# A change to a kernel

A Trainium2 kernel in raw Bass. Each change is traced through the code before it is run; then its result is given, and at the end why.

## The inputs

From the reference program:

~~~python
kernel_name = 'mk_lm_tower_d2_tok_ids1024_r4_1f51e0'
~~~

The reference program's inputs, by name, type and shape:

~~~text
x: int32 [64, 256]
L0_tok_consts: float32 [8]
L0_tok_W: float32 [256, 56]
L0_tok_b: float32 [256]
L0_ffn_w_gate: float32 [768, 256]
L0_ffn_w_up: float32 [768, 256]
L0_ffn_w_down: float32 [256, 768]
L1_attn_Wq: float32 [256, 256]
L1_attn_Wk: float32 [256, 256]
L1_attn_Wv: float32 [256, 256]
L1_attn_Wo: float32 [256, 256]
L1_attn_w_score: float32 [16]
L1_ffn_W_r: float32 [256, 256]
L1_ffn_W_k: float32 [256, 256]
L1_ffn_W_v: float32 [256, 256]
L1_ffn_mu_r: float32 [256]
L1_ffn_mu_k: float32 [256]
~~~

## The kernel

This version passes the check below. Parts that the changes do not touch are left out, as marked.

~~~python
from contextlib import ExitStack
import numpy as np
import concourse.bass as bass
from concourse import mybir
ALU = mybir.AluOpType
ACT = mybir.ActivationFunctionType
AX = mybir.AxisListType
F32 = mybir.dt.float32
F16 = mybir.dt.float16
BF16 = mybir.dt.bfloat16
I32 = mybir.dt.int32
I16 = mybir.dt.int16
# ... lines 13 to 22 left out
TOPK = 64
# ... lines 24 to 33 left out
    def plus(self, k):
        return At(self.off + k, self.j, self.trips)
# ... lines 36 to 55 left out
def over_batches(eng, body, first, last, counters=()):
# ... lines 57 to 62 left out
    trips = (NB - first - last) // 2
# ... lines 64 to 70 left out
    for n in range(NB - last, NB):
# ... lines 72 to 344 left out
def attn0_phase(nc, sem, G):
    with ExitStack() as own:
# ... lines 347 to 374 left out
        with nc.Block() as block:
# ... lines 376 to 414 left out
            def _(pe):
# ... lines 416 to 442 left out
                def scores(at, g):
                    wait(pe, S["qk_ready"], at.count(G4, g + 1))
                    for pr in range(2):
                        n = 2 * g + pr
                        wait(pe, S["exp_ready"], at.count(PR, n - 1))
                        for part, (k0, q0, q1, o0) in enumerate(((0, 0, T, 0), (P, P, T, T))):
                            for h in range(2):
                                r = slice(64 * h, 64 * h + 64)
                                mm(psS[:, 2 * pr + h, o0:o0 + q1 - q0], qk[r, g % 2, 2 + pr, k0:k0 + P],
                                   qk[r, g % 2, pr, q0:q1], start=part == 0, stop=False, skip_group_check=True)
                        for h in range(2):
                            ins = mm(psS[:, 2 * pr + h, :].rearrange("p (b q) -> p b q", q=T)[:, :, 0:P],
                                     G.identb[:], G.causal[:].unsqueeze(1).broadcast_to([P, 2, P]),
                                     start=False, stop=True, skip_group_check=True)
                        ins.then_inc(S["scored"], 1)
# ... lines 458 to 490 left out
                def body(at):
                    has_next = at.j is not None or at.off + 1 < NB
                    has_last = at.j is not None or at.off > 0
                    if has_last:
                        values(at.plus(-1), 3)
                    turned(at, 1)
                    scores(at, 0)
                    if has_last:
# ... lines 499 to 502 left out
                    scores(at, 1)
                    values(at, 0)
                    turned(at, 3)
                    scores(at, 2)
# ... lines 507 to 509 left out
                    scores(at, 3)
# ... lines 511 to 514 left out
                    if has_next:
# ... lines 516 to 528 left out
            def _(act):
# ... lines 530 to 549 left out
                def exps(at, g):
                    for pr in range(2):
                        n = 2 * g + pr
                        wait(act, S["scored"], at.count(PR, n + 1))
                        wait(act, S["valued"], at.count(G4, g - 1))
                        a.activation(e[:, n % 4], psS[:, 2 * pr:2 * pr + 2, 0:384], ACT.Exp,
                                     scale=ATT_SCALE).then_inc(S["exp_ready"], 1)
# ... lines 557 to 564 left out
                def body(at):
                    has_next = at.j is not None or at.off + 1 < NB
# ... lines 567 to 569 left out
                    exps(at, 0)
# ... lines 571 to 573 left out
                    exps(at, 1)
                    if has_next:
                        high(at.plus(1))
                    qk_copied(at, 3)
                    exps(at, 2)
                    if at.j is not None or at.off > 1:
                        xT_copied(at.plus(-2))
                    exps(at, 3)
# ... lines 582 to 584 left out
                    if has_next:
# ... lines 586 to 598 left out
            def _(dve):
# ... lines 600 to 639 left out
                def body(at):
                    last, this, nxt, second = at.plus(-1), at, at.plus(1), at.plus(2)
                    has_this = at.j is not None or at.off < NB
                    has_next = at.j is not None or at.off + 1 < NB
                    has_second = at.j is not None or at.off + 2 < NB
                    has_last = at.j is not None or at.off > 0
                    if has_next:
                        norm0(nxt)
                    if has_last:
                        added(last, 1)
                    if has_next:
                        parts(nxt)
                    if has_last:
                        wait(dve, S["h1_ready"], last.count(1, 1))
                        norm.moments(steps, v, 0, h1[:, last.slot])
                    if has_second:
                        wait(dve, S["h0_ready"], second.count(1, 1))
                        norm.moments(steps, v, 1, h0[:, second.slot])
                    if has_last or has_second:
                        norm.roots(steps, v, 0 if has_last else 1, 2 if has_second else 1)
                    if has_last:
                        norm1(last)
                    if has_this:
                        added(this, 0)
                    if has_last:
                        x2_largest(last)
# ... lines 666 to 964 left out
def down_phase(nc, sem, G):
    with ExitStack() as own:
# ... lines 967 to 994 left out
        with nc.Block() as block:
# ... lines 996 to 1031 left out
            def _(pe):
# ... lines 1033 to 1074 left out
                def body(at):
                    has_last = at.j is not None or at.off > 0
                    down(at)
                    if has_last:
# ... lines 1079 to 1081 left out
                    if has_last:
# ... lines 1083 to 1089 left out
            def _(act):
# ... lines 1091 to 1114 left out
                def body(at):
                    has_last = at.j is not None or at.off > 0
                    if has_last:
# ... lines 1118 to 1120 left out
                    if has_last:
# ... lines 1122 to 1124 left out
                    if has_last:
# ... lines 1126 to 1134 left out
            def _(dve):
# ... lines 1136 to 1153 left out
                def residual(at):
                    u = at.slot
                    wait(dve, S["summed"], at.count(1, 1))
                    dve.wait_ge(S[f"h1_in{u}"], at.half(16, 16))
                    wait(dve, S[f"h2_out{u}"], at.half(16))
                    v.scalar_tensor_tensor(h2[:, u], psD[:, u], unscale[:, 1:2], h1[:, u], ALU.mult, ALU.add).then_inc(S["h2_ready"], 1)
                    wait(dve, S["h2_ready"], at.count(1, 1))
                    wait(dve, S["x3_turned"], at.count(1))
                    norm.moments(steps, v, 0, h2[:, u])
                    norm.roots(steps, v, 0, 1)
                    norm.apply(v, 0, h2[:, u], [x3[:, kt, :] for kt in range(KT)]).then_inc(S["x3_ready"], 1)
                    wait(dve, S["x3_ready"], at.count(1, 1))
# ... lines 1166 to 1181 left out
                def body(at):
                    residual(at)
# ... lines 1184 to 1243 left out
def attn1_phase(nc, sem, G, out):
    with ExitStack() as own:
# ... lines 1246 to 1271 left out
        psA = own.enter_context(nc.psum_tensor("bps_gather", [P, 2, 512], F32))
# ... lines 1273 to 1277 left out
        S = {n: sem("b_" + n) for n in (
# ... lines 1279 to 1281 left out
            "x4_turned", "xp_ready", "mix_ready", "xm_ready", "r_summed", "th_ready", "kk_summed", "kr_ready", "ka_ready",
            "rv_summed", "rv_ready", "res_ready", "out0", "out1", "dve_step", "dve_waited", "init")}
        with nc.Block() as block:
# ... lines 1285 to 1311 left out
            def _(pe):
# ... lines 1313 to 1337 left out
                def scores(at, n):
                    u, hg, kt = at.slot, n // 2, n % 2
                    if n == 0:
                        pe.wait_ge(S[f"q_in{u}"], at.half(16, 16))
                    if n < 2:
                        wait(pe, S["kbd_ready"], at.count(2, n + 1))
                    else:
                        wait(pe, S["d_ready"], at.count(4, n - 1))
                    mm(psA[:, kt], qT[:, u, hg, kt * P:(kt + 1) * P], kbd[:, u, hg], start=True,
                       stop=True).then_inc(S["s_summed"], 1)
                def exps_turned(at, c):
                    wait(pe, S["p_ready"], at.count(4, 2 * (c // 2) + 2))
                    wait(pe, S["e_ready"], at.count(4, c - 1))
                    for i in range(2):
                        for kt in range(KT):
                            s = 2 * c + i
                            ins = turn(psE[:, c % 2, i * T + kt * P:i * T + (kt + 1) * P],
                                       pn[:, at.slot, kt, s * P:(s + 1) * P], G.ident[:])
                    ins.then_inc(S["p_turned"], 1)
                def values(at, half):
                    wait(pe, S["e_ready"], at.count(4, 2 * half + 2))
                    wait(pe, S["oT_ready"], at.count(2, half))
                    for i in range(4):
                        s = 4 * half + i
                        ins = mm(psO[64 * (i % 2):64 * (i % 2) + 64, i // 2, :], vv[:, at.slot, s].rearrange("p h d -> p (h d)"),
                                 e[:, s], start=True, stop=True)
                    ins.then_inc(S["valued"], 1)
                def back(at, half):
                    wait(pe, S["oT_ready"], at.count(2, half + 1))
                    if half == 1:
                        wait(pe, S["an_used"], at.count(2, 1))
                    else:
                        wait(pe, S["h3_ready"], at.count(1))
                    for i in range(2):
                        for kt in range(KT):
                            ins = turn(psM[:, kt, i * P:(i + 1) * P], oT[:, 2 * half + i, kt * P:(kt + 1) * P], G.ident[:])
                    ins.then_inc(S["back_turned"], 1)
                def attention_turned(at):
                    wait(pe, S["an_used"], at.count(2, 2))
                    wait(pe, S["an_ready"], at.count(1, 1))
                    for dh in range(DH):
                        for kt in range(KT):
                            ins = turn(psM[:, dh, kt * P:(kt + 1) * P],
                                       an[:, kt, 8 * dh:8 * dh + 8].rearrange("p h d -> p (h d)"), G.ident[:])
                    ins.then_inc(S["an_turned"], 1)
                def attention_out(at):
                    wait(pe, S["aT_ready"], at.count(1, 1))
                    for kt in range(KT):
                        for dh in range(DH):
                            ins = mm(psM[:, kt], aT[:, dh, kt * P:(kt + 1) * P], G.woT[:, dh, :], start=dh == 0, stop=dh == 1)
                    ins.then_inc(S["o_summed"], 1)
                def x4_turned(at):
                    wait(pe, S["x4_ready"], at.count(1, 1))
                    wait(pe, S["rv_ready"], at.count(1))
                    for dh in range(DH):
                        for kt in range(KT):
                            ins = turn(psF[:, dh, kt * P:(kt + 1) * P], x4[:, kt, dh * P:(dh + 1) * P], G.ident[:])
                    ins.then_inc(S["x4_turned"], 1)
                def receptance(at):
                    wait(pe, S["xm_ready"], at.count(2, 1))
                    for kt in range(KT):
                        for dh in range(DH):
                            ins = mm(psF[:, kt], xm[:, 0, dh, kt * P:(kt + 1) * P], G.wrT[:, dh, :], start=dh == 0, stop=dh == 1)
                    ins.then_inc(S["r_summed"], 1)
                def keys(at):
                    wait(pe, S["xm_ready"], at.count(2, 2))
                    wait(pe, S["th_ready"], at.count(1, 1))
                    for o in range(DH):
                        for dh in range(DH):
                            ins = mm(psF[:, o], G.wk2T[:, dh, o * P:(o + 1) * P], xm[:, 1, dh, :], start=dh == 0, stop=dh == 1)
                    ins.then_inc(S["kk_summed"], 1)
                def mixed(at):
                    wait(pe, S["ka_ready"], at.count(1, 1))
                    for kt in range(KT):
                        for dh in range(DH):
                            ins = mm(psF[:, kt], ka[:, dh, kt * P:(kt + 1) * P], G.wv2T[:, dh, :], start=dh == 0, stop=dh == 1)
                    ins.then_inc(S["rv_summed"], 1)
                def body(at):
                    last, this, nxt = at.plus(-1), at, at.plus(1)
                    if at.j is not None:
                        has_last = has_this = has_next = True
                    else:
                        has_last, has_this, has_next = at.off > 0, at.off < NB, at.off + 1 < NB
                    has_second = at.j is not None or at.off + 2 < NB
                    if has_next:
                        scores(nxt, 0)
                    if has_this:
                        exps_turned(this, 0)
                    if has_next:
                        scores(nxt, 1)
                    if has_this:
                        exps_turned(this, 1)
                        exps_turned(this, 2)
                        values(this, 0)
                        exps_turned(this, 3)
                    if has_last:
                        x4_turned(last)
                    if has_next:
                        scores(nxt, 2)
                    if has_this:
                        back(this, 0)
                        values(this, 1)
                    if has_next:
                        gather_values(nxt)
                        scores(nxt, 3)
                    if has_this:
                        back(this, 1)
                    if has_last:
                        receptance(last)
                    if has_second:
                        gather_keys(at.plus(2), 0)
                    if has_this:
                        attention_turned(this)
                    if has_last:
                        keys(last)
                    if has_second:
                        gather_keys(at.plus(2), 1)
                    if has_this:
                        attention_out(this)
                    if has_last:
                        mixed(last)
                gather_keys(At(0), 0)
                gather_keys(At(0), 1)
                for n in range(4):
                    scores(At(0), n)
                gather_values(At(0))
                gather_keys(At(1), 0)
                gather_keys(At(1), 1)
                over_batches(pe, body, 4, 2)
                body(At(NB))
            @block.scalar
            def _(act):
                a = nc.scalar
                def kept_values(at):
                    u = at.slot
                    wait(act, S["v_summed"], at.count(1, 1))
                    wait(act, S["valued"], at.count(2, -2))
                    src = psV[:, 0:D].rearrange("p (s h d) -> p s h d", s=8, h=2)
                    a.copy(vv[0:64, u, :, 0, 0:HD], src[0:64, :, 0])
                    a.copy(vv[64:128, u, :, 1, 0:HD], src[64:128, :, 1]).then_inc(S["vv_ready"], 1)
                def exps(at, n):
                    wait(act, S["d_ready"], at.count(4, n + 1))
                    p = pn[:, at.slot, n % 2, (n // 2) * 8 * TOPK:(n // 2 + 1) * 8 * TOPK]
                    a.activation(p, p, ACT.Exp, scale=ATT_SCALE).then_inc(S["p_ready"], 1)
                def exps_copied(at, c):
                    wait(act, S["p_turned"], at.count(4, c + 1))
                    wait(act, S["valued"], at.count(2, c // 2 - 1))
                    a.copy(e[:, 2 * c:2 * c + 2].rearrange("p s q -> p (s q)"), psE[:, c % 2]).then_inc(S["e_ready"], 1)
                def oT_copied(at, half):
                    wait(act, S["valued"], at.count(2, half + 1))
                    wait(act, S["back_turned"], at.count(2, half - 1))
                    a.copy(oT[:, 2 * half:2 * half + 2], psO[:]).then_inc(S["oT_ready"], 1)
                def attention_copied(at):
                    wait(act, S["an_turned"], at.count(1, 1))
                    wait(act, S["o_summed"], at.count(1))
                    a.copy(aT[:], psM[:]).then_inc(S["aT_ready"], 1)
                def x4_copied(at):
                    wait(act, S["x4_turned"], at.count(1, 1))
                    wait(act, S["xm_ready"], at.count(2))
                    wait(act, S["mix_ready"], at.count(1))
                    a.copy(xp[:, :, 1:T + 1], psF[:]).then_inc(S["xp_ready"], 1)
                    wait(act, S["xp_ready"], at.count(1, 1))
                    for i, mu in enumerate((G.mu_r1, G.mu_k1)):
                        for dh in range(DH):
                            ins = a.activation(mix[:, i, dh], xp[:, dh, 0:T], ACT.Copy, scale=mu[:, dh:dh + 1])
                    ins.then_inc(S["mix_ready"], 1)
                def squashed(at):
                    wait(act, S["r_summed"], at.count(1, 1))
                    wait(act, S["rv_ready"], at.count(1))
                    a.activation(th[:], psF[:], ACT.Tanh, scale=0.5).then_inc(S["th_ready"], 1)
                def rectified(at):
                    wait(act, S["kk_summed"], at.count(1, 1))
                    wait(act, S["ka_ready"], at.count(1))
                    a.activation(kr[:], psF[:], ACT.Relu).then_inc(S["kr_ready"], 1)
                def body(at):
                    last, this, nxt = at.plus(-1), at, at.plus(1)
                    if at.j is not None:
                        has_last = has_this = has_next = True
                    else:
                        has_last, has_this, has_next = at.off > 0, at.off < NB, at.off + 1 < NB
                    if has_this:
                        exps_copied(this, 0)
                        exps_copied(this, 1)
                    if has_next:
                        exps(nxt, 0)
                    if has_this:
                        exps_copied(this, 2)
                        oT_copied(this, 0)
                        exps_copied(this, 3)
                    if has_last:
                        x4_copied(last)
                    if has_next:
                        exps(nxt, 1)
                    if has_this:
                        oT_copied(this, 1)
                    if has_next:
                        kept_values(nxt)
                        exps(nxt, 2)
                    if has_last:
                        squashed(last)
                    if has_this:
                        attention_copied(this)
                    if has_last:
                        rectified(last)
                    if has_next:
                        exps(nxt, 3)
                act.wait_ge(S["init"], 1)
                for n in range(4):
                    exps(At(0), n)
                kept_values(At(0))
                over_batches(act, body, 4, 2)
                body(At(NB))
            @block.gpsimd
            def _(pool):
                g = nc.gpsimd
                def body(at):
                    wait(pool, S["kr_ready"], at.count(1, 1))
                    wait(pool, S["rv_summed"], at.count(1))
                    g.tensor_tensor(ka[:], kr[:], kr[:], ALU.mult).then_inc(S["ka_ready"], 1)
                    wait(pool, S["rv_ready"], at.count(1, 1))
                    wait(pool, S[f"out{at.slot}"], at.half(32))
                    g.tensor_tensor(res[:, at.slot], rv[:], h3[:, at.slot], ALU.add).then_inc(S["res_ready"], 1)
                over_batches(pool, body, 3, 1)
            @block.vector
            def _(dve):
                v = nc.vector
                steps = Steps(dve, S["dve_step"], S["dve_waited"])
                def select(at):
                    wait(dve, S["v_summed"], at.count(1, -1))
                    for kt in range(KT):
                        cols = at.count(H)
                        ranks = G.rank[:, kt, bass.ds(cols, H)] if at.j is not None else G.rank[:, kt, cols:cols + H]
                        ins = v.tensor_tensor(sel[:, at.slot, kt], ranks.unsqueeze(2).broadcast_to([P, H, TOPK]),
                                              G.slots[:].unsqueeze(1).broadcast_to([P, H, TOPK]), ALU.is_equal)
                    ins.then_inc(S["sel_ready"], 1)
                def kept_keys(at, hg):
                    wait(dve, S["k_summed"], at.count(2, hg + 1))
                    wait(dve, S["s_summed"], at.count(4, -4))
                    v.tensor_tensor(kbd[:, at.slot, hg], psA[:, hg], flat(G.own_head[:]), ALU.mult).then_inc(S["kbd_ready"], 1)
                def less_largest(at, n):
                    hg, kt = n // 2, n % 2
                    wait(dve, S["s_summed"], at.count(4, n + 1))
                    wait(dve, S["d_ready"], at.count(4, n))
                    scores = psA[:, kt].rearrange("p (h j) -> p h j", j=TOPK)
                    largest = mx[:, kt, 8 * hg:8 * hg + 8]
                    v.tensor_reduce(largest, scores, AX.X, ALU.max).then_inc(S["mx_ready"], 1)
                    wait(dve, S["mx_ready"], at.count(4, n + 1))
                    wait(dve, S["p_turned"], at.count(4, -4))
                    v.tensor_tensor(pn[:, at.slot, kt].rearrange("p (h j) -> p h j", j=TOPK)[:, 8 * hg:8 * hg + 8], scores,
                                    largest.unsqueeze(2).broadcast_to([P, 8, TOPK]), ALU.subtract).then_inc(S["d_ready"], 1)
                def normalised(at, half):
                    wait(dve, S["back_turned"], at.count(2, half + 1))
                    wait(dve, S["an_turned"], at.count(1))
                    heads = psM[:].rearrange("p k (h d) -> p k h d", d=32)
                    hs = slice(8 * half, 8 * half + 8)
                    steps.after(v.reciprocal(rec[:, :, hs], heads[:, :, :, HD]))
                    v.tensor_tensor(an[:, :, hs], heads[:, :, :, 0:HD],
                                    rec[:, :, hs].unsqueeze(3).broadcast_to([P, KT, 8, HD]), ALU.mult).then_inc(S["an_used"], 1)
                    if half == 1:
                        wait(dve, S["an_used"], at.count(2, 2))
                        v.tensor_copy(rec[:, :, 0:1], rec[:, :, 1:2]).then_inc(S["an_ready"], 1)
                        wait(dve, S["an_ready"], at.count(1, 1))
                def residual(at):
                    u = at.slot
                    wait(dve, S["o_summed"], at.count(1, 1))
                    dve.wait_ge(S[f"h2_in{u}"], at.half(16, 16))
                    wait(dve, S["res_ready"], at.count(1, -1))
                    v.tensor_tensor(h3[:, u], psM[:], h2[:, u], ALU.add).then_inc(S["h3_ready"], 1)
                def norm3(at):
                    u = at.slot
                    wait(dve, S["h3_ready"], at.count(1, 1))
                    wait(dve, S["x4_turned"], at.count(1))
                    norm.moments(steps, v, 0, h3[:, u])
                    norm.roots(steps, v, 0, 1)
                    norm.apply(v, 0, h3[:, u], [x4[:, kt, :] for kt in range(KT)]).then_inc(S["x4_ready"], 1)
                    wait(dve, S["x4_ready"], at.count(1, 1))
                def mixes(at):
                    wait(dve, S["mix_ready"], at.count(1, 1))
                    wait(dve, S["kk_summed"], at.count(1))
                    for i, mu in enumerate((G.mu_r, G.mu_k)):
                        for dh in range(DH):
                            ins = v.scalar_tensor_tensor(xm[:, i, dh], xp[:, dh, 1:T + 1], mu[:, dh:dh + 1], mix[:, i, dh],
                                                         ALU.mult, ALU.add)
                        ins.then_inc(S["xm_ready"], 1)
                def finished(at):
                    wait(dve, S["rv_summed"], at.count(1, 1))
                    wait(dve, S["res_ready"], at.count(1))
                    v.scalar_tensor_tensor(rv[:], th[:], 1.0, psF[:], ALU.add, ALU.mult).then_inc(S["rv_ready"], 1)
                def body(at):
                    last, this, nxt = at.plus(-1), at, at.plus(1)
                    if at.j is not None:
                        has_last = has_this = has_next = True
                    else:
                        has_last, has_this, has_next = at.off > 0, at.off < NB, at.off + 1 < NB
                    has_second = at.j is not None or at.off + 2 < NB
                    if has_next:
                        less_largest(nxt, 0)
                        less_largest(nxt, 1)
                    if has_last:
                        mixes(last)
                    if has_next:
# ... lines 1639 to 1646 stand in the diff
                        normalised(this, 1)
# ... lines 1648 to 1653 stand in the diff
                        finished(last)
                    if has_this:
                        norm3(this)
                steps.after(v.memset(vv[:], 0.0))
                v.memset(vv[0:64].rearrange("p u s h d -> p (u s) h d")[:, :, 0, HD:HD + 1], 1.0)
                v.memset(vv[64:128].rearrange("p u s h d -> p (u s) h d")[:, :, 1, HD:HD + 1], 1.0)
                v.memset(xp[:, :, 0:1], 0.0).then_inc(S["init"], 1)
                select(At(0))
                kept_keys(At(0), 0)
                kept_keys(At(0), 1)
                for n in range(4):
                    less_largest(At(0), n)
                select(At(1))
                kept_keys(At(1), 0)
                kept_keys(At(1), 1)
                over_batches(dve, body, 4, 2, [steps])
                body(At(NB))
def tower(nc, x, tok_consts, tok_w, tok_b, w_gate, w_up, w_down, wq, wk, wv, wo, w_score, w_r, w_k, w_v, mu_r, mu_k, out):
    with ExitStack() as ctx:
        def sb(name, shape, dt=F32):
            return ctx.enter_context(nc.sbuf_tensor(name, shape, dt))
        def scratch(name, shape, dt=F32):
            return nc.dram_tensor(name, shape, dt, kind="Internal").ap()
        class G:
            pass
        G.ident, G.ident16, G.identb = sb("ident", [P, P]), sb("ident16", [P, P], F16), sb("identb", [P, P], BF16)
        G.causal = sb("causal", [P, P], BF16)
        G.own_head = sb("own_head", [P, 8, TOPK])
        G.slots = sb("slots", [P, TOPK])
        G.w_score = sb("w_score", [P, HD])
        G.mu_r, G.mu_k, G.mu_r1, G.mu_k1 = (sb(n, [P, DH]) for n in ("mu_r", "mu_k", "mu_r1", "mu_k1"))
        G.tok_wT = sb("tok_wT", [RAW + 1, D])
        G.l1_wT = [sb(f"{n}T", [P, DH, D]) for n in ("wq", "wk", "wv", "wo", "w_r", "w_k", "w_v")]
        G.wqT, G.wkT, G.wvT, G.woT, G.wrT, G.wk2T, G.wv2T = G.l1_wT
        G.ffn_wT = [(sb(f"{n}_hi", s, F16), sb(f"{n}_lo", s, F16))
                    for n, s in (("w_gateT", [P, DH, FF]), ("w_upT", [P, DH, FF]), ("w_downT", [P, FT, D]))]
        G.w_unscale = sb("w_unscale", [P, 3])
        G.scale = sb("scale", [P, 15])
        G.scale_x = G.scale
        G.rank = sb("rank", [P, KT, NB * H])
        G.feats = scratch("feats_dram", [NB, P, KT * 64])
        G.h1 = scratch("h1_dram", [NB, P, KT * D])
        G.xT = scratch("xT_dram", [NB, P, DH * T])
        G.xhl = scratch("xhl_dram", [NB, P, 2 * DH * T], F16)
        G.gate = scratch("gate_dram", [NB, P, FT * T])
        G.gs = scratch("gated_dram", [NB, P, FT * T])
        G.prod = scratch("prod_dram", [NB, P, FT * T])
        G.h2 = scratch("h2_dram", [NB, P, KT * D])
        G.qT = scratch("qT_dram", [NB, P, DH * T])
        G.kv = scratch("kv_dram", [NB, P, KT * 3 * 2 * D], BF16)
        G.sc = scratch("key_scores_dram", [NB, H, T])
        def phase(build, *args):
            taken = []
            def own_sem(name):
                taken.append(nc.alloc_semaphore(name=name))
                return taken[-1]
            build(nc, own_sem, G, *args)
            nc.clear_and_free_semaphores(taken)
            nc.all_engine_barrier()
        phase(setup_phase, x, tok_consts, tok_w, tok_b, (w_gate, w_up, w_down), (wq, wk, wv, wo, w_r, w_k, w_v),
              mu_r, mu_k, w_score)
        phase(attn0_phase)
        phase(gate_phase)
        phase(silu_phase)
        phase(prod_phase)
        phase(down_phase)
        phase(topk_phase)
        phase(attn1_phase, out)
_INS = ["x", "L0_tok_consts", "L0_tok_W", "L0_tok_b", "L0_ffn_w_gate", "L0_ffn_w_up", "L0_ffn_w_down", "L1_attn_Wq",
        "L1_attn_Wk", "L1_attn_Wv", "L1_attn_Wo", "L1_attn_w_score", "L1_ffn_W_r", "L1_ffn_W_k", "L1_ffn_W_v",
        "L1_ffn_mu_r", "L1_ffn_mu_k"]
def kernel(**inputs):
    import numpy as _np
    import concourse.bacc as _bacc
    from concourse import mybir as _mybir
    from concourse.bass_utils import run_bass_kernel_spmd as _run
    nc = _bacc.Bacc("TRN2", target_bir_lowering=False, num_devices=1)
    arrays, args = {}, []
    for name in _INS:
        a = _np.ascontiguousarray(inputs[name])
        arrays[f"in_{name}"] = a
        args.append(nc.dram_tensor(f"in_{name}", a.shape, _mybir.dt.from_np(a.dtype), kind="ExternalInput").ap())
    args.append(nc.dram_tensor("out_0", (NB, T, D), F32, kind="ExternalOutput").ap())
    tower(nc, *args)
    return _run(nc, [arrays], core_ids=[0]).results[0]["out_0"]
~~~

## The check

Each version is built for the chip and then run in the instruction-level simulator with its race detector on. The run must end, and the outputs must be finite and agree with the reference within bounds. A version can fail by a data race, a semaphore race, a deadlock, NaN or inf, wrong values, a read of memory that it has not written, or a refusal by the build. The simulator fills memory that was never written with NaN and refuses most reads of bytes that still belong to an earlier tile. The race detector takes semaphore waits and drains, with what follows from them, as order. Queue order serves between TensorE's matmuls and transposes, except in the row-tile case below; on another engine it does not order a compute instruction's write after an earlier compute instruction's read, whatever the distance. It also counts as data races, when nothing orders them, two engines on one PSUM bank and 32-partition quadrant, reads included; two matmuls from different row tiles of one tiling mode into one bank and quadrant; and two Pool instructions in which different Q7 cores both read or both write the same 16 partitions, the cores being counted from each operand's start partition. A wait on an engine's compute instruction covers its earlier compute instructions. Most reads of SBUF or PSUM bytes last written under another tensor's name are refused, padding included.

## Change 1, to the kernel above

~~~diff
--- before.py
+++ after.py
@@ -1639,8 +1639,6 @@
                         less_largest(nxt, 2)
                     if has_this:
                         normalised(this, 0)
-                    if has_second:
-                        select(at.plus(2))
                     if has_next:
                         less_largest(nxt, 3)
                     if has_this:
@@ -1648,6 +1646,7 @@
                     if has_second:
                         kept_keys(at.plus(2), 0)
                         kept_keys(at.plus(2), 1)
+                        select(at.plus(2))
                     if has_this:
                         residual(this)
                     if has_last:
~~~

### Trace

1. The hunks, in order.
 - Hunk 1 removes `if has_second: select(at.plus(2))` from between `normalised(this, 0)` and `less_largest(nxt, 3)` in the vector body of `attn1_phase`. It touches `sel[:, slot]`, reads `G.rank` and `G.slots`, waits on `v_summed` and increments `sel_ready`.
 - Hunk 2 adds the same call after `kept_keys(at.plus(2), 0)` and `kept_keys(at.plus(2), 1)`, under the same `has_second`. Those calls wait on `k_summed` and `s_summed`, read `psA[:, 0]` and `psA[:, 1]`, write `kbd` and increment `kbd_ready`.

2. Counts. `at.count(H)` is used as the column offset of a batch, and `count(4, n + 1)` as a per-batch total, so `count(m, k)` is m times the batch number plus k. `select` does one increment of `sel_ready` per batch, on its last instruction. The count per batch is unchanged by the move, so no total is lost. Only the position in the vector stream changes.

3. Operands. The `tensor_tensor` with `ALU.is_equal` over `sel[:, at.slot, kt]` is the same instruction with the same operands, and its column range from `at.plus(2)` is under the same guard. No shape, space or legality question opens.

4. Is the reuse of the `sel` slot still covered? `wait(dve, S["v_summed"], at.count(1, -1))` for batch 2 asks for 1, which is the value gather of batch 0, the previous batch of that slot by two-slot rotation. The prologue's `gather_values(At(0))` supplies it. In body(1), `select(3)` asks for 2, supplied by `gather_values(nxt)` of body(0). A later position makes this wait no weaker, and the wait line closes the overwrite question for the value gather.

5. Vector prologue. The order is `select(At(0))`, `kept_keys(At(0), 0)`, `kept_keys(At(0), 1)`, four `less_largest`, `select(At(1))`, `kept_keys(At(1), 0)`, `kept_keys(At(1), 1)`. In each pair the selection precedes the keys. On entry to body(0), `sel_ready` has been raised to 2.

6. Body(0), vector side, after the change. `has_second` is true for batch 2. `kept_keys(2, 0)` begins with `wait(dve, S["k_summed"], at.count(2, hg + 1))`, which asks for 2*2+1 = 5. The vector queue executes in order, so `select(2)`, the third increment of `sel_ready`, cannot start until this wait passes.

7. Who raises `k_summed` to 5? The tensor prologue calls `gather_keys` for batches 0 and 1, two halves each, giving 4. The fifth increment belongs to `gather_keys(at.plus(2), 0)` in body(0). Its body is in the left-out lines before `scores`. The printed lines fix its role: `kept_keys` takes `psA[:, hg]`, a 512-wide bank of 8 heads by `TOPK` = 64, the tensor is named `bps_gather`, and `sel` is a one-hot `[P, H, TOPK]` made by comparing `rank` with `slots`. The gather of kept keys therefore needs `sel` of its own batch as operand. Does it wait for `sel_ready`? The wait is not printed; but the reader on the tensor engine needs order against the vector write, and `sel_ready` is the signal that `select` raises for it. For batch 2 that means `sel_ready` at 3.

8. Could something else release the tensor engine? At body(0), `sel_ready` is 2 and only the vector stream calls `select`. The vector stream stands at `k_summed` >= 5, and the tensor stream stands at `gather_keys(2, 0)` with `k_summed` at 4. Each waits for the other. The cycle is closed on the first body and does not depend on timing.

9. Could the tensor engine be stuck earlier? Before `gather_keys(2, 0)` it needs `back(this, 1)`, which waits on `an_used` of `normalised(this, 0)`. That call precedes `less_largest(nxt, 3)` and is still ahead of the block. `scores(nxt, 3)` waits on `d_ready` from `less_largest(nxt, 1)`. So both engines reach the points of steps 6 and 7.

10. The remaining case is a tensor gather with no such wait. The gather of batch 2 would then read `sel` slot 0 before `select(2)` wrote it. The passing version would also need an ordering for this pair, and the waits printed on the tensor side supply none for it, so this case is unlikely.

11. Weighing. The slot reuse and the operands hold. The keys of batch 2 are awaited before the selection that the gather needs is issued, a circular wait between vector and tensor engines in body(0), on every schedule. One unseen link is the `sel_ready` wait inside `gather_keys`. The forecast is a deadlock.

Verdict before the run: it deadlocks (chance of passing: 2 in 100).

### Result

The version deadlocked.

~~~text
DeadlockException: Deadlock detected!
simulate(): machine quiescent with 9 timeline(s) still parked — deadlock:
  Core 0: PE waits for DVE, DVE waits for PE.
  The program has branches, so an instruction said to be still to come may never run.
  Core 0: PE is stuck at I-6960 (EventSemaphore, just before kernel.py:1323): b_sel_ready (Sem106) is 2 and must be >= 3. DVE I-8644 (TensorTensor, kernel.py:1570) would add 1, but comes 5 instructions after I-8637, where DVE is stuck; 5 more instructions would add to it.
  Core 0: DVE is stuck at I-8637 (EventSemaphore, just before kernel.py:1576): b_k_summed (Sem107) is 4 and must be >= 5. PE I-6966 (Matmult, kernel.py:1323) would add 1, but comes 6 instructions after I-6960, where PE is stuck; 11 more instructions would add to it.
  Core 0: ACT is stuck at I-8112 (TensorCopy, kernel.py:1493): b_an_turned (Sem122) is 0 and must be >= 1. PE I-6972 (Matmult, kernel.py:1380) would add 1, but comes 11 instructions after I-6960, where PE is stuck; 7 more instructions would add to it.
  Core 0: SP is stuck at I-6653 (DMACopy, kernel.py:1294): b_h3_ready (Sem125) is 0 and must be >= 1. DVE I-8647 (TensorTensor, kernel.py:1605) would add 1, but comes 7 instructions after I-8637, where DVE is stuck; 7 more instructions would add to it.
  Core 0: PL is stuck at I-8514 (TensorTensor, kerne
~~~

## Trying a fix

Steps 6 to 8 found this cycle. PE at kernel.py:1323 needs b_sel_ready 3 and has 2; DVE before kernel.py:1576 needs b_k_summed 5 and has 4. The repair must issue `select(at.plus(2))` before `kept_keys(at.plus(2), 0)`, still behind `normalised(this, 1)`.

~~~diff
--- before.py
+++ after.py
@@ -1645,7 +1645,7 @@
                         normalised(this, 1)
                     if has_second:
+                        select(at.plus(2))
                         kept_keys(at.plus(2), 0)
                         kept_keys(at.plus(2), 1)
-                        select(at.plus(2))
                     if has_this:
                         residual(this)
~~~

In body(0) `select` can raise `sel_ready` to 3 before the `k_summed` wait. What now precedes it, `less_largest(nxt, 3)` and `normalised(this, 1)`, needs `scores(nxt, 3)` and `back(this, 1)`, both ahead of `gather_keys(at.plus(2), 0)` on the tensor engine, so no new cycle forms. Counts and storage are unchanged, and the `v_summed` wait still guards the slot. The remaining risk is a left-out line that relied on the earlier place, which is unlikely. Chance of passing: 95 in 100.

The patched version passed the check.

The pass confirms that `select(at.plus(2))` ahead of both `kept_keys` calls ends the cycle; the patched version was not run on a chip. It cures the fault without added waits, and gives up only the selection's place behind the keys. "The repair must issue" it "still behind `normalised(this, 1)`" is too strong: that place keeps the change, while the cure needs only the place ahead of `kept_keys(at.plus(2), 0)`.

## Why change 1 failed

The deciding rule is that a producer may not stand behind a wait that can be met only after its own output has been consumed. It comes from the code and the message. Before the change, `select(at.plus(2))` stood between `normalised(this, 0)` and `less_largest(nxt, 3)`, and so ahead of both `kept_keys` calls, so the signal for a batch's gather depended on no gather of that batch.

A chip would hang too (not run): the debugging page of the Trainium skill names an unsatisfiable set of semaphore waits as a usual cause.

The trace in hindsight. The forecast was right, by the real cause. Steps 6 to 8 decided it, and they hold. Step 7 inferred the `sel_ready` wait inside `gather_keys`, which stands in left-out lines, from the printed ones; the message confirms it, which settles the open case of step 10. Step 9's claim that both engines reach these points is borne out too. Step 4 rested on a two-slot rotation, since `at.slot` is left out; the deadlock does not test it, and the pass of the patched version is consistent with it.

To carry over. When a producer call is moved later within one engine's stream, check every wait it now stands behind: if the increment that one needs comes, directly or through other engines, only after a wait for this call's own signal, the engines wait for each other. The semaphores' values at entry to the loop body show whether the increment is still to come.
